# A change to a kernel

A Trainium2 kernel in Tile for eight cores. Each change is traced through the code before it is run; then its result is given, and at the end why.

## The inputs

From the reference program:

~~~python
kernel_name = 'mk_conv_attn_hybrid_d2_conv_nhwc512_r2_d53e91'
~~~

The reference program's inputs, by name, type and shape, before any split over the cores:

~~~text
x: bfloat16 [4, 32, 32, 256]
L0_conv_W_theta: bfloat16 [256, 32]
L0_conv_b_theta: bfloat16 [32]
L0_conv_W_phi: bfloat16 [256, 32]
L0_conv_b_phi: bfloat16 [32]
L0_conv_W_g: bfloat16 [256, 32]
L0_conv_b_g: bfloat16 [32]
L0_conv_W_out: bfloat16 [32, 256]
L0_conv_b_out: bfloat16 [256]
L1_attn_w_qkv: bfloat16 [768, 256]
L1_attn_w_out: bfloat16 [256, 256]
L1_attn_b_out: bfloat16 [256]
L1_ffn_W_gate: bfloat16 [256, 16]
L1_ffn_W1: bfloat16 [16, 256, 512]
L1_ffn_W2: bfloat16 [16, 512, 256]
~~~

## The kernel

This version passes the check below. Lines that stand in the diff are not repeated here, as marked.

~~~python
import numpy as np
from concourse import bass, mybir
from concourse.libnrt import PhysicalAddress, get_dma_mask_from_physical, logical_to_physical_core_id
F16 = mybir.dt.float16
F32 = mybir.dt.float32
BF = mybir.dt.bfloat16
I32 = mybir.dt.int32
U32 = mybir.dt.uint32
AF = mybir.ActivationFunctionType
OP = mybir.AluOpType
AX = mybir.AxisListType
ET = mybir.EngineType
TB = 128
NOVF = 7
SCR = 1152
NCOL = SCR + TB
def input_shard_spec():
    return {"x": (("core_a", "core_b"), None, None, None)}
def _consts():
    c16 = np.zeros((128, 304), np.float16)
    c16[:, 0:128] = np.eye(128)
    c16[:, 128:256] = np.triu(np.ones((128, 128)), 1)
    for p in range(128):
        c16[p, 256 + p // 8] = 0.125
    c16[:, 272:288] = np.arange(16)
    c16[:, 288:296] = np.arange(128)[:, None] + 128 * np.arange(8)[None, :]
    return c16
def _peer(arm, r):
    dst = logical_to_physical_core_id(arm.logical - arm.logical % 8 + r, arm.node_id_4)
    pa = PhysicalAddress.from_phys(dst)
    return {"pid": pa.pnc, "routing_id": pa.rid, "dma_engine_mask": get_dma_mask_from_physical(arm.pa.phys, dst)}
def kernel(tc, ins, outs):
    nc = tc.nc
    T, A, V, G = nc.tensor, nc.scalar, nc.vector, nc.gpsimd
    import ml_dtypes
    c16_d = nc.inline_tensor(_consts(), name="c16_d")
    idb_d = nc.inline_tensor(np.eye(128).astype(ml_dtypes.bfloat16), name="idb_d")
    iota_d = nc.inline_tensor(np.tile(2 * np.arange(1024), (128, 1)).astype(np.float16), name="iota_d")
    o7_d = nc.inline_tensor(np.repeat(np.arange(NOVF), 16)[None, :].astype(np.float32), name="o7_d")
    pid = nc.partition_id([ET.SP])
    hb = pid % 2
    ob = 1 - hb
    with (
        tc.sbuf_pool(name="sb", bufs=1) as sb,
        tc.sbuf_pool(name="wk", bufs=2) as wk,
        tc.psum_pool(name="pu", bufs=2) as pu,
        tc.psum_pool(name="pg", bufs=4) as pg,
    ):
        def unit():
            return pu.tile([128, 2, 512], F32, name="u")
        def gbank(dt=F32):
            return pg.tile([128, 512 if dt == F32 else 1024], dt, name="g", tag="g")
        sx = sb.tile([128, 1152], F16, name="sx")
# ... lines 54 to 63 stand in the diff
            nc.sync.dma_start(out=x[:, 4 * i:4 * i + 4], in_=x_d[bass.ds(r0, 512)].rearrange("(j p) c -> p j c", p=128))
        wtp = sb.tile([128, 3, 2, 32], BF, name="wtp")
        bcol = sb.tile([128, 3], BF, name="bcol")
        for i, n in enumerate(("theta", "phi", "g")):
            nc.scalar.dma_start(out=wtp[:, i], in_=ins[f"L0_conv_W_{n}"].rearrange("(k p) f -> p k f", p=128))
        for i, n in enumerate(("theta", "phi")):
            nc.scalar.dma_start(out=bcol[:, i:i + 1], in_=ins[f"L0_conv_b_{n}"][None, :, None].to_broadcast([4, 32, 1]))
        c16 = sb.tile([128, 304], F16, name="c16")
        nc.sync.dma_start(out=c16[:], in_=c16_d[:, :])
        idh, tri, avg, io16, sid = c16[:, 0:128], c16[:, 128:256], c16[:, 256:272], c16[:, 272:288], c16[:, 288:296]
        wo0 = sb.tile([33, 256], BF, name="wo0")
        nc.sync.dma_start(out=bcol[0:32, 2:3], in_=ins["L0_conv_b_g"][:, None])
        nc.sync.dma_start(out=wo0[0:32], in_=ins["L0_conv_W_out"][:, :])
        nc.sync.dma_start(out=wo0[32:33], in_=ins["L0_conv_b_out"][None, :])
        wr = sb.tile([128, 5, 256], BF, name="wr")
        for i, r0 in enumerate((hb * 128, ob * 128, 256 + hb * 128, 256 + ob * 128, 512 + hb * 128)):
            nc.sync.dma_start(out=wr[:, i], in_=ins["L1_attn_w_qkv"][bass.ds(r0, 128)])
        wor = sb.tile([128, 2, 2, 128], BF, name="wor")
        for i, r0 in enumerate((hb * 128, ob * 128)):
            nc.sync.dma_start(out=wor[:, :, i], in_=ins["L1_attn_w_out"][:, bass.ds(r0, 128)].rearrange("(k p) c -> p k c", p=128))
        bo1 = sb.tile([1, 256], BF, name="bo1")
        nc.sync.dma_start(out=bo1[:], in_=ins["L1_attn_b_out"][None, :])
        wg = sb.tile([128, 2, 16], BF, name="wg")
        nc.sync.dma_start(out=wg[:], in_=ins["L1_ffn_W_gate"].rearrange("(k p) e -> p k e", p=128))
        iota = sb.tile([128, 1024], F16, name="iota")
        o7 = sb.tile([1, NOVF, 16], F32, name="o7")
        nc.sync.dma_start(out=iota[:], in_=iota_d[:, :])
        nc.sync.dma_start(out=o7[:], in_=o7_d.rearrange("a (i e) -> a i e", e=16))
        W1 = sb.tile([128, 16, 2, 512], BF, name="W1")
        W2 = sb.tile([128, 16, 4, 256], BF, name="W2")
        for q4 in range(4):
            nc.sync.dma_start(out=W1[:, 4 * q4:4 * q4 + 4], in_=ins["L1_ffn_W1"][4 * q4:4 * q4 + 4].rearrange("e (k p) h -> p e k h", p=128))
            nc.sync.dma_start(out=W2[:, 4 * q4:4 * q4 + 4], in_=ins["L1_ffn_W2"][4 * q4:4 * q4 + 4].rearrange("e (k p) h -> p e k h", p=128))
        ones = sb.tile([128, 128], F16, name="ones")
        V.memset(ones[:], 1.0)
        onesb = sb.tile([1, 128], BF, name="onesb")
        G.memset(onesb[:], 1.0)
        epsc = sb.tile([128, 1], F32, name="epsc")
# ... lines 102 to 112 stand in the diff
        for k in range(2):
            for j in range(4):
                T.transpose(p[:, (4 * k + j) * 128:(4 * k + j + 1) * 128], x[:, half * 4 + j, k * 128:(k + 1) * 128], idb[:])
        V.tensor_copy(xT[:, 0, half * 512:(half + 1) * 512], p[:, 0:512])
        A.copy(xT[:, 1, half * 512:(half + 1) * 512], p[:, 512:1024])
    wrep = sb.tile([128, 2, 2, 4, 32], BF, name="wrep")
    for i in range(2):
        V.tensor_copy(wrep[:, i], wtp[:, i, :, None, :].to_broadcast([128, 2, 4, 32]))
    bf32 = sb.tile([128, 2], F32, name="bf32")
    V.tensor_copy(bf32[:], bcol[:, 0:2])
    th = sb.tile([128, 512], F16, name="th")
    ph = sb.tile([128, 1024], F16, name="ph")
    for i, half in ((0, 0), (1, 0), (1, 1)):
        p = gbank()
        for k in range(2):
            T.matmul(p[:], lhsT=wrep[:, i, k].rearrange("p r f -> p (r f)"), rhs=xT[:, k, half * 512:half * 512 + 512], start=k == 0, stop=k == 1)
        dst = (th if i == 0 else ph)[:, half * 512:half * 512 + 512]
        if half == 0 and i == 1:
            V.tensor_scalar(dst, p[:], bf32[:, i:i + 1], None, OP.add)
        else:
            A.activation(dst, p[:], AF.Identity, bias=bf32[:, i:i + 1])
    ga = sb.tile([128, 8, 33], F16, name="ga")
    G.memset(ga[:, :, 32:33], 1.0)
    p = gbank()
    for c in range(8):
        for k in range(2):
            T.matmul(p[:, c * 32:c * 32 + 32], lhsT=xT[:, k, c * 128:c * 128 + 128], rhs=wtp[:, 2, k], start=k == 0, stop=k == 1)
    A.copy(ga[:, :, 0:32], p[:, 0:256].rearrange("p (c f) -> p c f", f=32))
    bgl = sb.tile([32, 33], BF, name="bgl")
    G.memset(bgl[:], 0.0)
    G.tensor_copy(bgl[:, 32:33], bcol[0:32, 2:3])
    wa = sb.tile([33, 257], F16, name="wa")
    G.memset(wa[0:32, 256:257], 0.0)
    G.memset(wa[32:33, 256:257], 1.0)
    G.tensor_copy(wa[0:32, 0:256], wo0[0:32])
    p = gbank()
    T.matmul(p[0:33, 0:256], lhsT=bgl[:], rhs=wo0[0:32], start=True, stop=True)
    V.tensor_tensor(wa[32:33, 0:256], p[32:33, 0:256], wo0[32:33], OP.add)
# ... lines 151 to 157 stand in the diff
        st = wk.tile([128, 6], F32, name="st", bufs=4)
        V.bn_stats(st[:], src[:, c])
        V.bn_aggr(mv[:, c], st[:])
# ... lines 161 to 171 stand in the diff
        for j in range(2):
            r = 32 * ((2 * c + j) % 4)
            T.matmul(u[:, j], lhsT=th[r:r + 32, c * 128:c * 128 + 128], rhs=ph[r:r + 32, j * 512:j * 512 + 512], start=True, stop=True)
        nm = wk.tile([128, 1], F32, name="nm", bufs=4)
        V.reduce_max(nm[:], u[:], AX.XY, negate=True)
        es[c] = e = wk.tile([128, 8, 128], F16, name="e0", bufs=3)
        A.activation(e[:].rearrange("p m n -> p (m n)"), u[:].rearrange("p j n -> p (j n)"), AF.Exp, bias=nm[:])
    def turn(c):
        p = gbank(F16)
        for m in range(8):
            T.transpose(p[:, m * 128:m * 128 + 128], es[c][:, m], idh)
        ts[c] = eT = wk.tile([128, 8, 128], F16, name="eT", bufs=3)
        return p, eT
# ... lines 185 to 203 stand in the diff
            T.transpose(pT[:, k * 128:k * 128 + 128], xn[:, c, k * 128:k * 128 + 128], idh)
        for k in range(2):
# ... lines 206 to 233 stand in the diff
        p = gbank()
        for k in range(2):
            T.matmul(p[:], lhsT=wT[:, g, k], rhs=xnT[:, k], start=k == 0, stop=k == 1)
        A.activation(q[:, g], p[:], AF.Copy, scale=SC)
    ql = sb.tile([128, 128], F16, name="ql")
    kl = sb.tile([128, 2, 128], F16, name="kl")
    for half, (act, lm) in enumerate(((xnT, xlT), (pxnT, pxlT))):
        p = gbank()
        for i, w in enumerate((0, 2, 3)):
            for k in range(2):
                T.matmul(p[:, i * 64:i * 64 + 64], lhsT=wT[:, w, k], rhs=lm[:, k], start=k == 0, stop=k == 1)
        hs = slice(half * 64, half * 64 + 64)
        A.activation(ql[:, hs], p[:, 0:64], AF.Copy, scale=SC)
        V.tensor_copy(kl[:, 0, hs], p[:, 64:128])
        V.tensor_copy(kl[:, 1, 64 - half * 64:128 - half * 64], p[:, 128:192])
        p = gbank()
        for k in range(2):
            T.matmul(p[:], lhsT=wT[:, 2, k], rhs=act[:, k], start=k == 0, stop=k == 1)
        A.copy(kT[:, half * 512:half * 512 + 512], p[:])
        p = gbank()
        for c4 in range(4):
# ... lines 255 to 260 stand in the diff
    E2 = sb.tile([128, 4, 128], F32, name="E2")
    s2 = sb.tile([128, 4], F32, name="s2")
    for pr in range(2):
        u = unit()
        for j in range(2):
            r = 32 * (2 * pr + j)
            T.matmul(u[:, j, 0:128], lhsT=ql[r:r + 32], rhs=kl[r:r + 32, 0], start=True, stop=True)
        nm = wk.tile([128, 2], F32, name="nm2")
        V.reduce_max(nm[:], u[:, :, 0:128], AX.X, negate=True)
# ... lines 270 to 300 stand in the diff
        u = unit()
        r = 32 * h
        for j in range(2):
            T.matmul(u[:, j], lhsT=ql[r:r + 32], rhs=kT[r:r + 32, j * 512:j * 512 + 512], start=True, stop=True)
        nm = wk.tile([128, 1], F32, name="nm", bufs=4)
# ... lines 306 to 312 stand in the diff
    def k3_v(h):
        p = gbank()
        for c in range(8):
            T.matmul(p[:, 0:33], lhsT=ts[h][:, c], rhs=va[:, c, h], start=c == 0, stop=c == 7)
# ... lines 317 to 380 stand in the diff
    def l1_out(c):
        p = gbank()
        T.matmul(p[:, 0:256], lhsT=onesb[:], rhs=bo1[:], start=True, stop=False)
        for g in range(2):
            T.matmul(p[:, 0:256], lhsT=aT[:, g, c * 128:c * 128 + 128], rhs=woT[:, g].rearrange("p k c -> p (k c)"), start=False, stop=g == 1)
# ... lines 386 to 392 stand in the diff
            T.transpose(pT[:, k * 128:k * 128 + 128], xn2[:, c, k * 128:k * 128 + 128], idh)
        A.copy(xn2T[:, :, c * 128:c * 128 + 128], pT.rearrange("p (k n) -> p k n", k=2))
        ts[c] = p
    def l1_logits(c):
        p = ts[c]
        for k in range(2):
            T.matmul(p[:, 128:144], lhsT=xn2T[:, k, c * 128:c * 128 + 128], rhs=wg[:, k], start=k == 0, stop=k == 1)
# ... lines 400 to 406 stand in the diff
    for kk in range(2):
        V.tensor_tensor(oh[:, kk], io16[:, None, :].to_broadcast([128, 4, 16]), idxf[:, :, kk:kk + 1].to_broadcast([128, 4, 16]), OP.is_equal)
    M = sb.tile([128, 4, 16], F16, name="M")
    V.tensor_tensor(M[:], oh[:, 0], oh[:, 1], OP.add)
    p = gbank()
    for c in range(4):
        T.matmul(p[:, 64:80], lhsT=ones[:], rhs=M[:, c], start=c == 0, stop=c == 3)
    for c in range(4):
        for c2 in range(c):
            T.matmul(p[:, c * 16:c * 16 + 16], lhsT=ones[:], rhs=M[:, c2], start=c2 == 0, stop=False)
        T.matmul(p[:, c * 16:c * 16 + 16], lhsT=tri, rhs=M[:, c], start=c == 0, stop=True)
    cnt = sb.tile([128, 17], F32, name="cnt")
    V.memset(cnt[:, 0:1], 0.0)
    V.tensor_copy(cnt[:, 1:17], p[:, 64:80])
    inc_ = sb.tile([128, 17], F32, name="incl")
    V.tensor_tensor_scan(inc_[:], cnt[:], cnt[:], 0.0, OP.add, OP.bypass)
    off = inc_[:, 0:16]
    base = sb.tile([128, 4, 16], F32, name="base")
    V.tensor_tensor(base[:], p[:, 0:64].rearrange("p (c e) -> p c e", c=4), off[:, None, :].to_broadcast([128, 4, 16]), OP.add)
    tmp = sb.tile([128, 2, 4, 16], F32, name="tmp")
    V.tensor_tensor(tmp[:], base[:, None].to_broadcast([128, 2, 4, 16]), oh[:], OP.mult)
    pos = sb.tile([128, 2, 4], F32, name="pos")
    V.reduce_sum(pos[:], tmp[:], AX.X)
    psn = sb.tile([128, 4], F32, name="psn")
    V.scalar_tensor_tensor(psn[:], pos[:, 0], -1.0, pos[:, 1], OP.mult, OP.subtract)
    pdf = sb.tile([128, 4], F32, name="pdf")
    V.tensor_tensor(pdf[:], pos[:, 0], pos[:, 1], OP.subtract)
    V.scalar_tensor_tensor(pdf[:], pdf[:], -1.0, pdf[:], OP.mult, OP.max)
    V.tensor_scalar(pos[:], pos[:], 2.0, None, OP.mult)
    rint = sb.tile([1, 17 + 2 * NOVF], I32, name="rint")
    V.tensor_copy(rint[:, 0:16], off[0:1])
    P = sb.tile([128, 4, 1024], F16, name="P", tag="p8")
    for c in range(4):
        pa = wk.tile([128, 1024], F16, name="pa", tag="e0", bufs=3)
        if c % 2:
            A.activation(pa[:], iota[:], AF.Abs, bias=psn[:, c:c + 1])
            V.tensor_scalar(P[:, c], pa[:], pdf[:, c:c + 1], None, OP.is_equal)
        else:
            V.tensor_scalar(P[:, c], iota[:], pos[:, 0, c:c + 1], None, OP.is_equal)
            V.tensor_scalar(pa[:], iota[:], pos[:, 1, c:c + 1], None, OP.is_equal)
            V.tensor_tensor(P[:, c], P[:, c], pa[:], OP.add)
    xs = sb.tile([128, 2, NCOL], F16, name="xs")
    ys = sb.tile([128, 2, NCOL], F16, name="ys")
    G.memset(xs[:, :, 1024:NCOL], 0.0)
    us = [unit(), unit()]
    for c in range(4):
        for half in range(2):
            for k in range(2):
                T.matmul(us[half][:, k], lhsT=xn2[:, c, k * 128:k * 128 + 128], rhs=P[:, c, half * 512:half * 512 + 512], start=c == 0, stop=c == 3)
    A.copy(xs[:, :, 0:512], us[0][:])
    V.tensor_copy(xs[:, :, 512:1024], us[1][:])
    dl = sb.tile([128, 4, 16], F32, name="dl")
    V.tensor_tensor(dl[:], lg[:], m8[:, :, 0:1].to_broadcast([128, 4, 16]), OP.subtract)
    ex = sb.tile([128, 4, 16], F32, name="ex")
    A.activation(ex[:], dl[:], AF.Exp)
    sm = sb.tile([128, 4], F32, name="sm")
    V.reduce_sum(sm[:], ex[:], AX.X)
    V.reciprocal(sm[:], sm[:])
    V.tensor_tensor(ex[:], ex[:], M[:], OP.mult)
    Gt = sb.tile([128, 4, 16], F16, name="Gt")
    V.tensor_tensor(Gt[:], ex[:], sm[:, :, None].to_broadcast([128, 4, 16]), OP.mult)
    B8 = [128, 8, 16]
    Es = sb.tile(B8, F32, name="Es")
    El = sb.tile(B8, F32, name="El")
    V.tensor_tensor(Es[:], sid[:, :, None].to_broadcast(B8), off[:, None, :].to_broadcast(B8), OP.is_ge)
    V.tensor_tensor(El[:], sid[:, :, None].to_broadcast(B8), inc_[:, None, 1:17].to_broadcast(B8), OP.is_ge)
    V.tensor_tensor(Es[:], Es[:], El[:], OP.subtract)
    c1 = cnt[0:1, 1:17]
    ov = sb.tile([1, 16], F32, name="ov")
    ov2 = sb.tile([1, 16], F32, name="ov2")
    V.tensor_scalar(ov[:], c1, 128.5, None, OP.is_gt)
    for th_ in (256.5, 384.5):
        V.tensor_scalar(ov2[:], c1, th_, None, OP.is_gt)
        V.tensor_tensor(ov[:], ov[:], ov2[:], OP.add)
    oi = sb.tile([1, 16], F32, name="oi")
    V.tensor_tensor_scan(oi[:], ov[:], ov[:], 0.0, OP.add, OP.bypass)
    ox = sb.tile([1, 16], F32, name="ox")
    V.tensor_tensor(ox[:], oi[:], ov[:], OP.subtract)
    B7 = [1, NOVF, 16]
    ge = sb.tile(B7, F32, name="ge")
    V.tensor_tensor(ge[:], o7[:], ox[:, None, :].to_broadcast(B7), OP.is_ge)
    lt = sb.tile(B7, F32, name="lt")
    V.tensor_tensor(lt[:], o7[:], oi[:, None, :].to_broadcast(B7), OP.is_lt)
    sel = sb.tile(B7, F32, name="sel")
    V.tensor_tensor(sel[:], ge[:], lt[:], OP.mult)
    sA = sb.tile(B7, F32, name="sA")
    V.tensor_tensor(sA[:], o7[:], ox[:, None, :].to_broadcast(B7), OP.subtract)
    V.tensor_scalar(sA[:], sA[:], 128.0, 128.0, OP.mult, OP.add)
    cm = sb.tile([1, 16], F32, name="cm")
    V.tensor_scalar(cm[:], c1, -128.0, None, OP.add)
    V.tensor_tensor(sA[:], sA[:], cm[:, None, :].to_broadcast(B7), OP.min)
    V.tensor_tensor(sA[:], sA[:], off[0:1, None, :].to_broadcast(B7), OP.add)
    V.tensor_tensor(sA[:], sA[:], sel[:], OP.mult)
    se = sb.tile(B7, F32, name="se")
    V.tensor_tensor(se[:], sel[:], io16[0:1, None, :].to_broadcast(B7), OP.mult)
    ri = sb.tile([1, 1 + 2 * NOVF], F32, name="ri")
    V.tensor_copy(ri[:, 0:1], oi[:, 15:16])
    V.reduce_sum(ri[:, 1:1 + NOVF], sA[:], AX.X)
    V.reduce_sum(ri[:, 1 + NOVF:], se[:], AX.X)
    V.tensor_copy(rint[:, 16:], ri[:])
    def vload(ap, **kw):
# ... lines 508 to 515 stand in the diff
            for k in range(2):
                T.matmul(u[:, hc * 128:hc * 128 + 128], lhsT=w[:, k, hc * 128:hc * 128 + 128], rhs=xs[:, k, bass.ds(o, TB)], start=k == 0, stop=k == 1)
        h = wk.tile([128, 4, TB], F16, name="h")
        A.activation(h[:], u[:].rearrange("p (c n) -> p c n", c=4), AF.Gelu)
        return h
    def ffn2(w, o, h):
        y = gbank()
        for dc in range(2):
            for k in range(4):
# ... lines 525 to 534 stand in the diff
            c = e - 1
            p = unit()[:].rearrange("p a b -> p (a b)").bitcast(F16)[:, 0:1024]
            for s in range(8):
                T.transpose(p[:, s * 128:s * 128 + 128], P[:, c, s * 128:s * 128 + 128], idh)
            V.tensor_copy(PT[:, :, c * 128:c * 128 + 128], p.rearrange("p (s t) -> p s t", s=8))
        elif e == 5:
            u = unit()[:, 0]
            for s in range(8):
                for c in range(4):
# ... lines 544 to 561 stand in the diff
            s = 4 * s4 + i
            for k in range(2):
                T.transpose(p[:, (2 * i + k) * 128:(2 * i + k + 1) * 128], ys[:, k, s * 128:s * 128 + 128], idh)
            if s % 2:
# ... lines 566 to 592 stand in the diff
~~~

## The check

Each version is built for the chip and then run in the instruction-level simulator with its race detector on. The run must end, and the outputs must be finite and agree with the reference within bounds. A version can fail by a data race, a semaphore race, a deadlock, NaN or inf, wrong values, a read of memory that it has not written, or a refusal by the build. The simulator fills memory that was never written with NaN and refuses most reads of bytes that still belong to an earlier tile. Tile gives a tile its slot at its first write; tiles of one tag take their slots in the order in which the code first writes them, while other ready work may be reordered; a deadlock over slots is found when the kernel is built. The race detector takes semaphore waits and drains, with what follows from them, as order. Queue order serves between TensorE's matmuls and transposes, except in the row-tile case below; on another engine it does not order a compute instruction's write after an earlier compute instruction's read, whatever the distance. It also counts as data races, when nothing orders them, two engines on one PSUM bank and 32-partition quadrant, reads included; two matmuls from different row tiles of one tiling mode into one bank and quadrant; and two Pool instructions in which different Q7 cores both read or both write the same 16 partitions, the cores being counted from each operand's start partition. A wait on an engine's compute instruction covers its earlier compute instructions. Most reads of SBUF or PSUM bytes last written under another tensor's name are refused, padding included.

## Change 1, to the kernel above

~~~diff
--- before.py
+++ after.py
@@ -54,10 +54,10 @@
         rx = sb.tile([128, 1152], F16, name="rx")
         Z = sb.tile([128, 4, 32], F16, name="Z")
         Zp = sb.tile([128, 4, 32], F16, name="Zp")
-        every = sb.tile([128, 7, 2, 512], BF, name="every")
+        every = sb.tile([128, 7, 1024], BF, name="every")
         A.preload_act_table_set("natural_log_exp_and_others")
         x_d = ins["x"][0].rearrange("h w c -> (h w) c")
-        x = sb.tile([128, 8, 256], BF, name="x")
+        x = sb.tile([128, 8, 256], BF, name="x", tag="xx")
         idb = sb.tile([128, 128], BF, name="idb")
         nc.gpsimd.dma_start(out=idb[:], in_=idb_d[:, :])
         for i, r0 in enumerate((hb * 512, ob * 512)):
@@ -102,11 +102,11 @@
         V.memset(epsc[:], 1e-5)
         V.memset(every[:, 0:4], 0.0)
         G.memset(every[:, 4:7], 0.0)
-        with tc.collective(replica_groups=[list(range(8))], shared_outs=[rx[:], Zp[:], every[:]], sems=4) as cc:
+        with tc.collective(replica_groups=[list(range(8))], shared_outs=[rx[:], Zp[:], every[:]], sems=9) as cc:
             _body(**locals())
 def _body(tc, nc, T, A, V, G, cc, outs, sb, wk, unit, gbank, sx, rx, Z, Zp, every, x, idb, wtp, bcol, idh, tri, avg, io16, sid,
           wo0, wr, wor, bo1, wg, iota, o7, W1, W2, ones, onesb, epsc, **_):
-    s_x, s_z, s_o0, s_o1 = cc.sems
+    s_x, s_z, *s_o = cc.sems
     xT = sb.tile([128, 2, 1024], BF, name="xT", tag="x4")
     for half in range(2):
         p = gbank(BF)
@@ -151,7 +151,7 @@
     t = sb.tile([128, 4, 256], F32, name="t")
     mv = sb.tile([128, 4, 2], F32, name="mv")
     rstd = sb.tile([128, 4], F32, name="rstd")
-    xn = sb.tile([128, 4, 256], F16, name="xn")
+    xn = sb.tile([128, 4, 256], F16, name="xn", tag="n2")
     xnT = sx[:, 0:1024].rearrange("p (k n) -> p k n", k=2)
     xlT = sx[:, 1024:1152].rearrange("p (k n) -> p k n", k=2)
     def ln_stats(src, mv, rstd, c):
@@ -161,11 +161,9 @@
         lv = wk.tile([128, 1], F32, name="lv", bufs=4)
         A.activation(lv[:], mv[:, c, 1:2], AF.Ln, bias=epsc[:])
         A.activation(rstd[:, c:c + 1], lv[:], AF.Exp, scale=-0.5)
-    def pipeline(stages, n):
-        for step in range(n + len(stages) - 1):
-            for i in reversed(range(len(stages))):
-                if 0 <= step - i < n:
-                    stages[i](step - i)
+    def run(order, **stages):
+        for w in order.split():
+            stages[w[:-1]](int(w[-1]))
     es, ts = {}, {}
     def l0_scores(c):
         u = unit()
@@ -185,19 +183,21 @@
     def l0_turn(c):
         p, eT = turn(c)
         A.copy(eT[:].rearrange("p m n -> p (m n)"), p[:])
-    def l0_out(c):
-        p = gbank()
+    def l0_pv(c):
+        es[c] = p = gbank()
         for m in range(8):
             T.matmul(p[0:33, 0:128], lhsT=ga[:, m], rhs=ts[c][:, m], start=m == 0, stop=m == 7)
-        oT = wk.tile([33, 128], F16, name="oT")
+        ts[c] = oT = wk.tile([33, 128], F16, name="oT", bufs=3)
         V.tensor_copy(oT[:], p[0:33, 0:128])
+    def l0_out(c):
+        p, oT = es[c], ts[c]
         T.matmul(p[:, 128:385], lhsT=oT[:], rhs=wa[:], start=True, stop=True)
         rc = wk.tile([128, 1], F32, name="rc")
         V.reciprocal(rc[:], p[:, 384:385])
         V.scalar_tensor_tensor(t[:, c], p[:, 128:384], rc[:], x[:, c], OP.mult, OP.add)
         ln_stats(t, mv, rstd, c)
     def l0_norm(c):
-        G.tensor_scalar(xn[:, c], t[:, c], mv[:, c, 0:1], rstd[:, c:c + 1], OP.subtract, OP.mult)
+        V.tensor_scalar(xn[:, c], t[:, c], mv[:, c, 0:1], rstd[:, c:c + 1], OP.subtract, OP.mult)
         p = gbank()
         pT = p[:, 0:128].bitcast(F16)
         for k in range(2):
@@ -206,28 +206,31 @@
             T.matmul(p[:, 128 + k * 16:144 + k * 16], lhsT=xn[:, c, k * 128:k * 128 + 128], rhs=avg, start=True, stop=True)
         A.copy(xnT[:, :, c * 128:c * 128 + 128], pT.rearrange("p (k n) -> p k n", k=2))
         V.tensor_copy(xlT[:, :, c * 16:c * 16 + 16], p[:, 128:160].rearrange("p (k n) -> p k n", k=2))
-    pipeline([l0_scores, l0_turn, l0_out, l0_norm], 4)
+    wT = sb.tile([128, 5, 2, 128], BF, name="wT")
+    woT = sb.tile([128, 2, 2, 128], BF, name="woT")
+    def weights(j):
+        p = gbank(BF)
+        if j < 2:
+            i0, n = ((0, 4), (4, 1))[j]
+            for i in range(n):
+                for k in range(2):
+                    T.transpose(p[:, (i * 2 + k) * 128:(i * 2 + k + 1) * 128], wr[:, i0 + i, k * 128:(k + 1) * 128], idb[:])
+            A.copy(wT[:, i0:i0 + n].rearrange("p i k c -> p (i k c)"), p[:, 0:n * 256])
+        else:
+            for g in range(2):
+                for k in range(2):
+                    T.transpose(p[:, (g * 2 + k) * 128:(g * 2 + k + 1) * 128], wor[:, k, g], idb[:])
+            A.copy(woT[:].rearrange("p i k c -> p (i k c)"), p[:, 0:512])
+    run("s0 s1 t0 s2 t1 p0 s3 t2 o0 p1 t3 o1 p2 n0 o2 p3 n1 o3 w0 n2 w1 n3",
+        s=l0_scores, t=l0_turn, p=l0_pv, o=l0_out, n=l0_norm, w=weights)
     for arm in tc.SwitchCoreId([ET.Pool], n=128):
         cc.remote_dma(rx[:], sx[:], remote_sem=s_x, **_peer(arm, arm.logical % 8 ^ 1))
     cc.wait_inc(s_x, 16, acquire=[rx[:]])
     pxnT = rx[:, 0:1024].rearrange("p (k n) -> p k n", k=2)
     pxlT = rx[:, 1024:1152].rearrange("p (k n) -> p k n", k=2)
-    wT = sb.tile([128, 5, 2, 128], BF, name="wT")
-    for i0, n in ((0, 4), (4, 1)):
-        p = gbank(BF)
-        for i in range(n):
-            for k in range(2):
-                T.transpose(p[:, (i * 2 + k) * 128:(i * 2 + k + 1) * 128], wr[:, i0 + i, k * 128:(k + 1) * 128], idb[:])
-        A.copy(wT[:, i0:i0 + n].rearrange("p i k c -> p (i k c)"), p[:, 0:n * 256])
-    woT = sb.tile([128, 2, 2, 128], BF, name="woT")
-    p = gbank(BF)
-    for g in range(2):
-        for k in range(2):
-            T.transpose(p[:, (g * 2 + k) * 128:(g * 2 + k + 1) * 128], wor[:, k, g], idb[:])
-    A.copy(woT[:].rearrange("p i k c -> p (i k c)"), p[:, 0:512])
     SC = 32 ** -0.5
-    q = sb.tile([128, 2, 512], F16, name="q")
-    kT = sb.tile([128, 1024], F16, name="kT")
+    q = sb.tile([128, 2, 512], F16, name="q", tag="q2")
+    kT = sb.tile([128, 1024], F16, name="kT", tag="k2")
     va = sb.tile([128, 8, 4, 33], F16, name="va")
     G.memset(va[:, :, :, 32:33], 1.0)
     for g in range(2):
@@ -255,6 +258,7 @@
             for k in range(2):
                 T.matmul(p[:, c4 * 128:c4 * 128 + 128], lhsT=act[:, k, c4 * 128:c4 * 128 + 128], rhs=wT[:, 4, k], start=k == 0, stop=k == 1)
         V.tensor_copy(va[:, half * 4:half * 4 + 4, :, 0:32], p[:].rearrange("p (c h f) -> p c h f", c=4, h=4))
+    weights(2)
     A2 = sb.tile([128, 4, 128], F16, name="A2")
     AT2 = sb.tile([128, 4, 128], F16, name="AT2")
     ic = sb.tile([128, 4], F32, name="ic")
@@ -270,31 +274,31 @@
         for j in range(2):
             h = 2 * pr + j
             A.activation(E2[:, h], u[:, j, 0:128], AF.Exp, bias=nm[:, j:j + 1], accum_out=s2[:, h:h + 1])
-    r2 = sb.tile([128, 4], F32, name="r2")
-    V.reciprocal(r2[:], s2[:])
-    V.tensor_tensor(A2[:], E2[:], r2[:, :, None].to_broadcast([128, 4, 128]), OP.mult)
-    p = gbank(F16)
-    for h in range(4):
-        T.transpose(p[:, h * 128:h * 128 + 128], A2[:, h], idh)
-    V.tensor_copy(AT2[:], p[:, 0:512].rearrange("p (h c) -> p h c", h=4))
-    p = gbank()
-    T.matmul(p[:], lhsT=ones[:], rhs=A2[:].rearrange("p h c -> p (h c)"), start=True, stop=True)
-    n1 = sb.tile([128, 4], F32, name="n1")
-    V.reduce_max(n1[:], p[:].rearrange("p (h c) -> p h c", h=4), AX.X)
-    V.reciprocal(ic[:], n1[:])
     S = []
-    p = gbank()
-    for h in range(4):
-        T.matmul(p[:, h * 128:h * 128 + 128], lhsT=AT2[:, h], rhs=AT2[:, h], start=True, stop=True)
-    S0 = sb.tile([128, 4, 128], F16, name="S0")
-    V.tensor_tensor(S0[:], p[:].rearrange("p (h c) -> p h c", h=4), ic[:, :, None].to_broadcast([128, 4, 128]), OP.mult)
-    S.append(S0)
-    def s_step():
-        p = gbank()
+    def a2(_):
+        r2 = sb.tile([128, 4], F32, name="r2")
+        V.reciprocal(r2[:], s2[:])
+        V.tensor_tensor(A2[:], E2[:], r2[:, :, None].to_broadcast([128, 4, 128]), OP.mult)
+        p = gbank(F16)
         for h in range(4):
-            T.matmul(p[:, h * 128:h * 128 + 128], lhsT=S[-1][:, h], rhs=S[-1][:, h], start=True, stop=True)
-        Sn = sb.tile([128, 4, 128], F16, name=f"S{len(S)}")
-        V.scalar_tensor_tensor(Sn[:], S[-1][:], 2.0, p[:].rearrange("p (h c) -> p h c", h=4), OP.mult, OP.subtract)
+            T.transpose(p[:, h * 128:h * 128 + 128], A2[:, h], idh)
+        V.tensor_copy(AT2[:], p[:, 0:512].rearrange("p (h c) -> p h c", h=4))
+        p = gbank()
+        T.matmul(p[:], lhsT=ones[:], rhs=A2[:].rearrange("p h c -> p (h c)"), start=True, stop=True)
+        n1 = sb.tile([128, 4], F32, name="n1")
+        V.reduce_max(n1[:], p[:].rearrange("p (h c) -> p h c", h=4), AX.X)
+        V.reciprocal(ic[:], n1[:])
+    def s_step(i):
+        p = gbank()
+        a = S[-1] if i else AT2
+        for h in range(4):
+            T.matmul(p[:, h * 128:h * 128 + 128], lhsT=a[:, h], rhs=a[:, h], start=True, stop=True)
+        Sn = sb.tile([128, 4, 128], F16, name=f"S{i}")
+        pv = p[:].rearrange("p (h c) -> p h c", h=4)
+        if i:
+            V.scalar_tensor_tensor(Sn[:], a[:], 2.0, pv, OP.mult, OP.subtract)
+        else:
+            V.tensor_tensor(Sn[:], pv, ic[:, :, None].to_broadcast([128, 4, 128]), OP.mult)
         S.append(Sn)
     Wc = sb.tile([128, 4, 32], F16, name="Wc0")
     def k3_scores(h):
@@ -306,7 +310,6 @@
         V.reduce_max(nm[:], u[:], AX.XY, negate=True)
         es[h] = e = wk.tile([128, 8, 128], F16, name="e0", bufs=3)
         A.activation(e[:].rearrange("p m n -> p (m n)"), u[:].rearrange("p j n -> p (j n)"), AF.Exp, bias=nm[:])
-        s_step()
     def k3_turn(h):
         p, eT = turn(h)
         A.copy(eT[:].rearrange("p m n -> p (m n)"), p[:])
@@ -317,64 +320,69 @@
         r3 = wk.tile([128, 1], F32, name="r3")
         V.reciprocal(r3[:], p[:, 32:33])
         V.tensor_scalar(Wc[:, h], p[:, 0:32], r3[:], None, OP.mult)
-    pipeline([k3_scores, k3_turn, k3_v], 4)
-    s_step()
-    for i in range(6):
+    Ws = [Wc]
+    def w_step(i):
         p = gbank()
         for h in range(4):
-            T.matmul(p[:, h * 32:h * 32 + 32], lhsT=S[i][:, h], rhs=Wc[:, h], start=True, stop=True)
-        Wn = sb.tile([128, 4, 32], F16, name=f"Wc{i + 1}")
-        V.scalar_tensor_tensor(Wn[:], Wc[:], 2.0, p[:, 0:128].rearrange("p (h c) -> p h c", h=4), OP.mult, OP.subtract)
-        Wc = Wn
-    p = gbank()
-    for h in range(4):
-        T.matmul(p[:, h * 32:h * 32 + 32], lhsT=A2[:, h], rhs=Wc[:, h], start=True, stop=True)
-    V.tensor_tensor(Z[:], p[:, 0:128].rearrange("p (h c) -> p h c", h=4), ic[:, :, None].to_broadcast([128, 4, 32]), OP.mult)
+            T.matmul(p[:, h * 32:h * 32 + 32], lhsT=(S[i] if i < 6 else A2)[:, h], rhs=Ws[-1][:, h], start=True, stop=True)
+        pv = p[:, 0:128].rearrange("p (h c) -> p h c", h=4)
+        if i < 6:
+            Wn = sb.tile([128, 4, 32], F16, name=f"Wc{i + 1}")
+            V.scalar_tensor_tensor(Wn[:], Ws[-1][:], 2.0, pv, OP.mult, OP.subtract)
+            Ws.append(Wn)
+        else:
+            V.tensor_tensor(Z[:], pv, ic[:, :, None].to_broadcast([128, 4, 32]), OP.mult)
     e1 = sb.tile([128, 2, 4, 512], F16, name="e1", tag="p8")
     NM1 = sb.tile([128, 2, 4, 4, 32], F16, name="NM1")
     G.memset(NM1[:], 0.0)
     nmT1 = sb.tile([128, 2, 512], F16, name="nmT1")
-    for g in range(2):
-        for pr in range(2):
-            u = unit()
-            for j in range(2):
-                r = 32 * (2 * pr + j)
-                for c in range(4):
-                    T.matmul(u[:, j, c * 128:c * 128 + 128], lhsT=q[r:r + 32, g, c * 128:c * 128 + 128], rhs=kl[r:r + 32, g], start=True, stop=True)
-            V.reduce_max(NM1[:, g, :, 2 * pr:2 * pr + 2, 0].rearrange("p c h -> p h c"), u[:].rearrange("p j (c m) -> p j c m", c=4), AX.X, negate=True)
+    rs = sb.tile([128, 2, 512], F32, name="rs", tag="x4")
+    def k1_max(i):
+        g, pr = divmod(i, 2)
+        u = unit()
+        for j in range(2):
+            r = 32 * (2 * pr + j)
+            for c in range(4):
+                T.matmul(u[:, j, c * 128:c * 128 + 128], lhsT=q[r:r + 32, g, c * 128:c * 128 + 128], rhs=kl[r:r + 32, g], start=True, stop=True)
+        V.reduce_max(NM1[:, g, :, 2 * pr:2 * pr + 2, 0].rearrange("p c h -> p h c"), u[:].rearrange("p j (c m) -> p j c m", c=4), AX.X, negate=True)
+    def k1_nm(g):
         p = gbank(F16)
         for c in range(4):
             T.transpose(p[:, c * 128:c * 128 + 128], NM1[:, g, c].rearrange("p h f -> p (h f)"), idh)
-        V.tensor_copy(nmT1[:, g], p[:, 0:512])
-        for pr in range(2):
-            u = unit()
-            for j in range(2):
-                r = 32 * (2 * pr + j)
-                T.matmul(u[:, j], lhsT=kl[r:r + 32, g], rhs=q[r:r + 32, g], start=True, stop=False)
-                T.matmul(u[:, j], lhsT=ones[r:r + 32, :], rhs=nmT1[r:r + 32, g], start=False, stop=True)
-            A.activation(e1[:, g, 2 * pr:2 * pr + 2], u[:], AF.Exp)
-    rs = sb.tile([128, 2, 512], F32, name="rs", tag="x4")
-    for g in range(2):
+        A.copy(nmT1[:, g], p[:, 0:512])
+    def k1_exp(i):
+        g, pr = divmod(i, 2)
+        u = unit()
+        for j in range(2):
+            r = 32 * (2 * pr + j)
+            T.matmul(u[:, j], lhsT=kl[r:r + 32, g], rhs=q[r:r + 32, g], start=True, stop=False)
+            T.matmul(u[:, j], lhsT=ones[r:r + 32, :], rhs=nmT1[r:r + 32, g], start=False, stop=True)
+        A.activation(e1[:, g, 2 * pr:2 * pr + 2], u[:], AF.Exp)
+    def k1_sum(g):
         p = gbank()
         for h in range(4):
             T.matmul(p[32 * h:32 * h + 32], lhsT=ones[:, 0:32], rhs=e1[:, g, h], start=True, stop=True)
         ls = wk.tile([128, 512], F32, name="ls", bufs=1)
         A.activation(ls[:], p[:], AF.Ln)
         A.activation(rs[:, g], ls[:], AF.Exp, scale=-1.0)
+    run("c0 c1 a0 t0 c2 s0 t1 v0 c3 s1 t2 v1 s2 t3 v2 s3 m0 v3 s4 m1 s5 "
+        "w0 n0 w1 w2 e0 w3 w4 e1 w5 w6 m2 m3",
+        c=k3_scores, a=a2, s=s_step, t=k3_turn, v=k3_v, w=w_step, m=k1_max, n=k1_nm, e=k1_exp)
     for arm in tc.SwitchCoreId([ET.Pool], n=128):
         cc.remote_dma(Zp[:], Z[:], remote_sem=s_z, **_peer(arm, arm.logical % 8 ^ 1))
     cc.wait_inc(s_z, 16, acquire=[Zp[:]])
     aT = sb.tile([128, 2, 512], F16, name="aT")
-    for g in range(2):
+    def k1_z(g):
         p = gbank()
         for h in range(4):
             T.matmul(p[32 * h:32 * h + 32], lhsT=(Z, Zp)[g][:, h], rhs=e1[:, g, h], start=True, stop=True)
         V.tensor_tensor(aT[:, g], p[:], rs[:, g], OP.mult)
+    run("n1 e2 d0 e3 z0 d1 z1", n=k1_nm, e=k1_exp, d=k1_sum, z=k1_z)
     t2 = sb.tile([128, 4, 256], F32, name="t2")
     mv2 = sb.tile([128, 4, 2], F32, name="mv2")
     rstd2 = sb.tile([128, 4], F32, name="rstd2")
-    xn2 = sb.tile([128, 4, 256], F16, name="xn2")
-    xn2T = sb.tile([128, 2, 512], F16, name="xn2T")
+    xn2 = sb.tile([128, 4, 256], F16, name="xn2", tag="n2")
+    xn2T = sb.tile([128, 2, 512], F16, name="xn2T", tag="k2")
     lg = sb.tile([128, 4, 16], F32, name="lgt")
     m8 = sb.tile([128, 4, 8], F32, name="m8")
     i8 = sb.tile([128, 4, 8], U32, name="i8")
@@ -386,7 +394,7 @@
         V.tensor_tensor(t2[:, c], p[:, 0:256], t[:, c], OP.add)
         ln_stats(t2, mv2, rstd2, c)
     def l1_norm(c):
-        G.tensor_scalar(xn2[:, c], t2[:, c], mv2[:, c, 0:1], rstd2[:, c:c + 1], OP.subtract, OP.mult)
+        V.tensor_scalar(xn2[:, c], t2[:, c], mv2[:, c, 0:1], rstd2[:, c:c + 1], OP.subtract, OP.mult)
         p = gbank()
         pT = p[:, 0:128].bitcast(F16)
         for k in range(2):
@@ -400,7 +408,7 @@
         A.copy(lg[:, c], p[:, 128:144])
         V.max(m8[:, c], lg[:, c])
         V.max_index(i8[:, c], m8[:, c], lg[:, c])
-    pipeline([l1_out, l1_norm, l1_logits], 4)
+    run("o0 o1 n0 o2 n1 g0 o3 n2 g1 n3 g2 g3", o=l1_out, n=l1_norm, g=l1_logits)
     idxf = sb.tile([128, 4, 2], F16, name="idxf")
     V.tensor_copy(idxf[:], i8[:, :, 0:2])
     oh = sb.tile([128, 2, 4, 16], F16, name="oh")
@@ -508,8 +516,11 @@
         return nc.values_load_multi_w_load_instructions(ap, skip_runtime_bounds_check_because="offsets are sums of counts that add to 1024", **kw)[1]
     PT = sb.tile([128, 8, 512], F16, name="PT")
     gs = sb.tile([128, 8], F32, name="gs")
-    W1s = sb.tile([128, 2, 512], BF, name="W1s")
-    W2s = sb.tile([128, 4, 256], BF, name="W2s")
+    W1s = [sb.tile([128, 2, 512], BF, name=f"W1s{i}") for i in range(2)]
+    W2s = [sb.tile([128, 4, 256], BF, name=f"W2s{i}") for i in range(2)]
+    def fetch(i):
+        V.tensor_copy(W1s[i % 2][:], W1[:, bass.ds(exq[i], 1)].rearrange("p a k h -> p (a k) h"))
+        V.tensor_copy(W2s[i % 2][:], W2[:, bass.ds(exq[i], 1)].rearrange("p a k h -> p (a k) h"))
     def ffn1(w, o):
         u = gbank()
         for hc in range(4):
@@ -525,10 +536,12 @@
                 T.matmul(y[:, dc * 128:dc * 128 + 128], lhsT=w[:, k, dc * 128:dc * 128 + 128], rhs=h[:, k], start=k == 0, stop=k == 3)
         V.tensor_copy(ys[:, :, bass.ds(o, TB)], y[:, 0:256].rearrange("p (k n) -> p k n", k=2))
     offp = vload(rint[0:1, 0:16], engines=[ET.PE, ET.DVE], min_val=0, max_val=1024)
+    (nov,) = vload(rint[0:1, 16:17], min_val=0, max_val=NOVF)
+    stp = vload(rint[0:1, 17:17 + NOVF], engines=[ET.PE, ET.DVE], min_val=0, max_val=1024)
+    exq = vload(rint[0:1, 17 + NOVF:], engines=[ET.DVE], min_val=0, max_val=15)
     hs = {}
-    for e in range(17):
-        if e < 16:
-            hs[e] = ffn1(W1[:, e], offp[e])
+    for e in range(16):
+        hs[e] = ffn1(W1[:, e], offp[e])
         if e:
             ffn2(W2[:, e - 1], offp[e - 1], hs.pop(e - 1))
         if 1 <= e <= 4:
@@ -544,18 +557,22 @@
                     T.matmul(u[:, s * 16:s * 16 + 16], lhsT=P[:, c, s * 128:s * 128 + 128], rhs=Gt[:, c], start=c == 0, stop=c == 3)
             V.tensor_tensor(Es[:], Es[:], u[:, 0:128].rearrange("p (s e) -> p s e", s=8), OP.mult)
             V.reduce_sum(gs[:], Es[:], AX.X)
-    (nov,) = vload(rint[0:1, 16:17], min_val=0, max_val=NOVF)
-    stp = vload(rint[0:1, 17:17 + NOVF], engines=[ET.PE, ET.DVE], min_val=0, max_val=1024)
-    exq = vload(rint[0:1, 17 + NOVF:], engines=[ET.DVE], min_val=0, max_val=15)
-    def overflow(i):
-        if i < NOVF:
-            with tc.If(nov > i):
-                V.tensor_copy(W1s[:], W1[:, bass.ds(exq[i], 1)].rearrange("p a k h -> p (a k) h"))
-                V.tensor_copy(W2s[:], W2[:, bass.ds(exq[i], 1)].rearrange("p a k h -> p (a k) h"))
-                ffn2(W2s, stp[i], ffn1(W1s, stp[i]))
-                overflow(i + 1)
-    overflow(0)
-    ysl = sb.tile([128, 8, 256], F16, name="ysl")
+        elif e in (9, 11):
+            fetch((e - 9) // 2)
+    def overflow(i, w2, o, h):
+        if i == NOVF:
+            ffn2(w2, o, h)
+            return
+        with tc.If(nov > i) as c:
+            if i >= 2:
+                fetch(i)
+            h2 = ffn1(W1s[i % 2], stp[i])
+            ffn2(w2, o, h)
+            overflow(i + 1, W2s[i % 2], stp[i], h2)
+        with c.Else():
+            ffn2(w2, o, h)
+    overflow(0, W2[:, 15], offp[15], hs.pop(15))
+    ysl = sb.tile([128, 8, 256], F16, name="ysl", tag="xx")
     for s4 in range(2):
         p = gbank(F16)
         for i in range(4):
@@ -566,27 +583,24 @@
                 A.activation(ysl[:, s], p[:, i * 256:i * 256 + 256], AF.Copy, scale=gs[:, s:s + 1])
             else:
                 V.tensor_scalar(ysl[:, s], p[:, i * 256:i * 256 + 256], gs[:, s:s + 1], None, OP.mult)
-    oc = sb.tile([128, 2, 512], BF, name="oc")
+    oc = sb.tile([128, 1024], BF, name="oc", tag="q2")
     acc = [unit(), unit()]
     for s in range(6):
         for c in range(4):
             T.matmul(acc[c // 2][:, c % 2, 0:256], lhsT=PT[:, s, c * 128:c * 128 + 128], rhs=ysl[:, s], start=s == 0, stop=False)
     o_d = outs[0].rearrange("b h w c -> (b h w) c").rearrange("(r j p) c -> p r j c", p=128, j=4)
-    for piece in range(2):
-        for c2 in range(2):
-            c = 2 * piece + c2
-            p = acc[piece][:, c2]
-            for s in (6, 7):
-                T.matmul(p[:, 0:256], lhsT=PT[:, s, c * 128:c * 128 + 128], rhs=ysl[:, s], start=False, stop=s == 7)
-            V.tensor_tensor(oc[:, piece, c2 * 256:c2 * 256 + 256], p[:, 0:256], t2[:, c], OP.add)
-        so = (s_o0, s_o1)[piece]
-        for arm in tc.SwitchCoreId([ET.Pool], n=512):
-            r = arm.logical % 8
-            if r:
-                cc.remote_dma(every[:, r - 1, piece], oc[:, piece], remote_sem=so, **_peer(arm, 0))
-            else:
-                cc.wait_inc(so, 3 * 16 + 4 * 8, acquire=[every[:, :, piece]])
-        for r in range(8):
-            eng = nc.sync if r % 2 == 0 or piece == 0 else nc.scalar
-            src = oc[:, piece] if r == 0 else every[:, r - 1, piece]
-            eng.dma_start(out=o_d[:, r, 2 * piece:2 * piece + 2], in_=src.rearrange("p (j c) -> p j c", j=2))
+    for c in range(4):
+        p = acc[c // 2][:, c % 2, 0:256]
+        for s in (6, 7):
+            T.matmul(p, lhsT=PT[:, s, c * 128:c * 128 + 128], rhs=ysl[:, s], start=False, stop=s == 7)
+        V.tensor_tensor(oc[:, c * 256:c * 256 + 256], p, t2[:, c], OP.add)
+    for arm in tc.SwitchCoreId([ET.Pool], n=512):
+        r = arm.logical % 8
+        if r:
+            cc.remote_dma(every[:, r - 1], oc[:], remote_sem=s_o[r - 1], **_peer(arm, 0))
+        else:
+            for k in range(7):
+                cc.wait_inc(s_o[k], 16 if k < 3 else 8, acquire=[every[:, k]])
+    for r, eng in ((0, nc.sync), (1, nc.sync), (2, nc.scalar), (3, nc.sync), (4, nc.scalar), (5, nc.sync), (6, nc.scalar), (7, nc.sync)):
+        src = every[:, r - 1] if r else oc[:]
+        eng.dma_start(out=o_d[:, r], in_=src.rearrange("p (j c) -> p j c", j=4))
~~~

### Trace

**Step 1. Inventory, in diff order.**
- `every` becomes `[128, 7, 1024]`, `x` gets tag `xx`, and `sems` goes from 4 to 9, unpacked as `s_x, s_z, *s_o`.
- `xn` gets tag `n2`, and `pipeline` becomes `run(order, ...)`.
- `l0_out` splits into `l0_pv` and `l0_out`; `oT` gets bufs=3; the normalisation moves from G to V.
- Weight transposes become `weights(j)`; `q` gets tag `q2` and `kT` tag `k2`.
- The landmark chain becomes `a2`, `s_step`, `w_step`; the k1 loops become `k1_max`, `k1_nm`, `k1_exp`, `k1_sum`, `k1_z`.
- `xn2` shares `n2` and `xn2T` shares `k2`; the l1 order is rewritten.
- `W1s` and `W2s` become pairs with `fetch(i)`; the register loads move before the expert loop, which is now `range(16)`.
- `overflow(i, w2, o, h)` carries `h` through nested `If`/`Else`.
- `ysl` shares `xx`, `oc` shares `q2`, and the output goes in one piece with seven semaphores.

**Step 2. Shared tags.** `sb` has bufs=1, so each second tile needs the first to be finished with. `x` (8·256·2 = 4096 bytes) is last read by `V.scalar_tensor_tensor(t[:, c], ..., x[:, c], ...)` in `o3`; `ysl`, also 4096 bytes, is first written after the experts. `xn` is last read in `n3`, before `xn2`. `q` is last read in `e3`, before `oc`. `kT` is last read in the k3 scores, before `xn2T`. All four pairs are equal in size, with separate lifetimes.

**Step 3. The l0 order.** The word order is `s0 s1 t0 s2 t1 p0 s3 t2 o0 p1 t3 o1 p2 n0 o2 p3 n1 o3 w0 n2 w1 n3`. Does any dictionary entry get replaced too early? `es[0]` is read in `t0`, replaced by the PSUM tile in `p0`, and read in `o0`. `ts[0]` is read in `p0` and becomes `oT` there. The `g` tag has 4 slots, first written t0, t1, p0, t2, p1, t3, p2, n0 and so on. p0's bank is held until `o0`, which comes before `p1`, so no more than four need be live. `e0` with 3 slots: `s3` follows `t0`. The bank used by `l0_pv` is read by V into `oT`, and the next matmul in that bank reads `oT`, which orders the two engines.

**Step 4. Normalisation on V.** `V.tensor_scalar(xn[:, c], t[:, c], mv..., rstd..., ...)` reads fp32 in SBUF with two fp32 pointer scalars. The page on DVE scalar operands requires the two to share a dtype, and they do. It is legal.

**Step 5. The landmark chain.** `a0` comes before `s0`, so `AT2` and `ic` are written. `s0` to `s5` make S0 to S5, each squaring the previous one. `v3` precedes `w0`, so all of `Wc` is written; `w0` to `w5` use S0 to S5 and `w6` uses `A2` into `Z`, which is sent afterwards. For the middle trip `w3`, `S[3]` exists and `Ws[-1]` is Wc3. The count of six matches the old code.

**Step 6. k1.** m0 and m1 have g = 0 and precede `n0`; e0 and e1 follow it. m2 and m3 precede `n1`, followed by e2 and e3. `d0` writes `rs[:, 0]` before `z0` reads it, and `d1` comes before `z1`. In `k1_exp`, different row tiles go to different banks `u[:, j]`, so the row-tile rule holds.

**Step 7. l1 order.** `o0 o1 n0 o2 n1 g0 o3 n2 g1 n3 g2 g3`: `ts[c]` holds a bank from n to g. At `n2` the held banks are n1 and n2, with `o3` finishing. Four slots suffice.

**Step 8. Register loads.** `rint` has 17 + 14 = 31 columns; `V.tensor_copy(rint[:, 16:], ri[:])` stands above the loads, so the moved reads have a writer. DVE now holds 16 + 7 + 7 + 1 = 31 values early. The Trainium skill does not say how many registers exist; this remains open.

**Step 9. Expert loop and fetch.** e = 0 makes `hs[0]`; e = 9 calls `fetch(0)` and e = 11 `fetch(1)`, neither hidden by the `1 <= e <= 4` or `e == 5` arms. e = 15 makes `hs[15]` and consumes `hs[14]`. Level 2's `fetch(2)` overwrites `W1s[0]` and `W2s[0]`, last used by level 0's `ffn1` and level 1's `ffn2`; level 2's own `w2` is `W2s[1]`. Weight contents are right. Expert 15's `ys` write still precedes every overflow write, so values are right too.

**Step 10. Slots of `h` in the recursion.** The tile is `h = wk.tile([128, 4, TB], F16, name="h")`, with no `bufs`, and `wk` has bufs=2. Can three be alive?
- Before level 0: `hs[15]`, say slot 1. `hs[14]` was consumed at e = 15, so slot 2 is free.
- Level 0, inside `tc.If(nov > 0)`: `h2 = ffn1(W1s[0], stp[0])` takes slot 2. Then `ffn2(w2, o, h)` reads `hs[15]`.
- Still inside that `If`: `overflow(1, ...)` opens `tc.If(nov > 1)` and its first `ffn1(W1s[1], stp[1])` wants a third tile of tag `h`.

Is slot 1 free by then? The `If` body has read `hs[15]`, but `with c.Else(): ffn2(w2, o, h)` of level 0 reads it too, and is written after the whole nested body. A tile's release depends on all of its accessors, so `hs[15]` is not released before that `Else`. Slot 2 is level 0's `h2`, read by level 1's `ffn2` after the new `ffn1`, and again by level 1's `Else`. Neither slot can be freed ahead of level 1's `A.activation(h[:], ...)`.

**Step 11. Can reordering help?** A block under `If` is scheduled as one unit, so level 0's `Else` cannot move into the middle of level 0's body. The activation waits for a release that needs the `Else`, and the `Else` waits for the body containing the activation. The old recursion had no such chain: `ffn2(W2s, stp[i], ffn1(W1s, stp[i]))` finished its `h` before `overflow(i + 1)`, and had no `Else`. Only release bookkeeping per branch would break this cycle, and no printed line shows that.

**Step 12. Other tiles in the recursion.** `u` and `y` come from `gbank()` and end inside their own call, so the four banks do not fill. `W1s` and `W2s` are fixed tiles.

**Step 13. Output.** Sender r writes `every[:, r - 1]` and raises `s_o[r - 1]`; core 0 waits 16 for k = 0..2 and 8 for k = 3..6. The total 3·16 + 4·8 = 80 matches the old constant, with cores 1 to 3 on core 0's die. Each semaphore has one sender. `p (j c) -> p j c` with j = 4 gives c = 256, matching `oc`.

**Step 14. Weighing.** The rewritten schedules, tags, and semaphores close. The three live `h` tiles against two slots arise from the code's structure on every schedule, whatever the data, and would be met while building. The register count is a lesser, unproven risk. The forecast is a slot deadlock found by the build, unless releases are tracked per branch.

Verdict before the run: it deadlocks (chance of passing: 24 in 100).

### Result

The version deadlocked.

~~~text
concourse.bass_interp.DeadlockException: Deadlock detected!
Tile h_1866 (needed by I-1856, BassTileConditionalBlock from kernel.py::566) is waiting for a slot of tag 'h' (without tag= or offset=, a tile's tag is its name) of pool 'wk' (bufs=2); all of that tag's slots are held by h_1822, h_1844.
If the tiles on a line above must be live at the same time, raise bufs= for their tag or give some of them another tag.
Core 0, ins I-3365, BassTileRelease from test.py::541 deadlocked waiting for instruction I-1874, InstMatmult from kernel.py::536 to complete in instruction I-3365
Core 0, ins I-3365, BassTileRelease from test.py::541 deadlocked waiting for instruction I-2066, InstMatmult from kernel.py::536 to complete in instruction I-3365
Core 0, ins I-3365, BassTileRelease from concourse/ke
~~~

## Trying a fix

Steps 10 and 11 found this. By instruction numbers, h_1822 is likely `hs[15]`, h_1844 level 0's `h2`, and h_1866 level 1's, in block I-1856. The repair can supply one slot per live `h`: `hs[15]` plus seven `h2` is 8. The message's last line is cut.

~~~diff
--- before.py
+++ after.py
@@ -122,5 +122,5 @@
     V.tensor_copy(bf32[:], bcol[:, 0:2])
     th = sb.tile([128, 512], F16, name="th")
-    ph = sb.tile([128, 1024], F16, name="ph")
+    ph = sb.tile([128, 1024], F16, name="ph", tag="ph2")
     for i, half in ((0, 0), (1, 0), (1, 1)):
         p = gbank()
@@ -372,5 +372,5 @@
         cc.remote_dma(Zp[:], Z[:], remote_sem=s_z, **_peer(arm, arm.logical % 8 ^ 1))
     cc.wait_inc(s_z, 16, acquire=[Zp[:]])
-    aT = sb.tile([128, 2, 512], F16, name="aT")
+    aT = sb.tile([128, 2, 512], F16, name="aT", tag="ph2")
     def k1_z(g):
         p = gbank()
@@ -527,5 +527,5 @@
             for k in range(2):
                 T.matmul(u[:, hc * 128:hc * 128 + 128], lhsT=w[:, k, hc * 128:hc * 128 + 128], rhs=xs[:, k, bass.ds(o, TB)], start=k == 0, stop=k == 1)
-        h = wk.tile([128, 4, TB], F16, name="h")
+        h = wk.tile([128, 4, TB], F16, name="h", bufs=8)
         A.activation(h[:], u[:].rearrange("p (c n) -> p c n", c=4), AF.Gelu)
         return h
~~~

Eight slots hold `hs[15]` and all seven `h2`, so no activation waits for an enclosing `Else`. They add 6144 bytes per partition to about 205700, against about 212,800 usable. `aT` takes the slot of `ph`, last read in `s3`, and gives 2048 back, leaving about 3000. The risks left are the 31 values held early on DVE and reads of `W2s` in an `Else` after a nested `fetch`. Passing is the likelier outcome. Chance of passing: 66 in 100.

The patched version passed the check.

The run shows that eight slots are enough for `hs[15]` and the seven `h2`, and the 31 early DVE values and the `W2s` reads pass as well. It cures the fault for the check; the patched version was not run on a chip. It gives up 6144 bytes for slots, of which the `ph`/`aT` sharing returns 2048. By the try's own figures the room left is about 3000 bytes, and about 950 would be left without the sharing. Those figures do not call for it, and no run tried the slots without it.

## Why change 1 failed

A tile's slot is released only after all of its accessors, and an `If` block is scheduled as one unit. Both rules come from the language. A tile first written before an `If` and read in its `Else` therefore keeps its slot through the whole nested body before it.

Before the change, `ffn2(W2s, stp[i], ffn1(W1s, stp[i]))` finished with its `h` before the next level opened, and there was no `Else`, so two slots were enough.

On a chip. The build stops while the instructions are being ordered, so no program exists and nothing reaches a chip.

The trace in hindsight. Steps 10 and 11 decided it, and they hold.

Step 5 is false in "S0 to S5, each squaring the previous one": S0 is `AT2`'s product scaled by `ic`, and only S1 to S5 use a previous S, as twice it minus its product.

Step 9 is right that level 1's `ffn2` is the last use of `W2s[0]` before `fetch(2)`. Level 1's `Else` reads it too, later in the code, but it runs only when level 2 does not, so the values stay right.

Step 11's doubt about "release bookkeeping per branch" is settled: both slots stay held. Step 8's open register count is settled for this check, since the patched version keeps those loads.

When a tile first written before a nested `If` is read in its `Else`, count it as live through that whole body, and expect a slot deadlock when more tiles of the tag are live at the deepest level than its `bufs`.
